# Rounds of multi-head attention and gated mixture layers with residual updates

A Trainium2 kernel in raw Bass, and a series of changes to it. Each change is traced through the code, then its result is given.

The kernel runs `LAST` = `UNITS + 3` iterations as a software pipeline: iteration `j` prepares attention for unit `j`, finishes attention and prepares the mixture for unit `j - 1`, and completes the mixture over the two iterations after that. Each iteration has eight slots; `pass1` fills the `S1` banks with scores for the row maxima, `pass2` recomputes attention scores with the negated maxima folded in as extra rows of `Qs` against rows of ones in `Ks`, and `values` accumulates in `Y`. The sync engine issues all DMA traffic, the tensor engine multiplies and transposes, the scalar engine copies and exponentiates, and the vector and GPSIMD engines handle reductions, normalisation, masks and sums. Order between engines comes from `Signal` semaphores; those that count per iteration are seeded with `first`, and `at(j, n, lag)` gives the value to wait for.

## The inputs

The reference program's inputs, by name, type and shape:

~~~text
L0_attn_a_x: float32 [8, 512, 128]
L0_attn_a_wq: float32 [128, 128]
L0_attn_a_bq: float32 [128]
L0_attn_a_wk: float32 [128, 128]
L0_attn_a_bk: float32 [128]
L0_attn_a_wv: float32 [128, 128]
L0_attn_a_bv: float32 [128]
L0_attn_a_wp: float32 [128, 128]
L0_attn_a_bp: float32 [128]
L0_attn_b_W_attn: float32 [128, 384]
L0_attn_b_b_attn: float32 [384]
L0_attn_b_W_proj: float32 [128, 128]
L0_attn_b_b_proj: float32 [128]
L0_ffn_Wq: float32 [128, 512]
L0_ffn_Wk: float32 [128, 512]
L0_ffn_Ws: float32 [128, 40]
L0_ffn_Wd: float32 [128, 40]
L0_ffn_Wv: float32 [5, 128, 64]
L0_ffn_Wo: float32 [5, 64, 128]
~~~

## The kernel

This version passes the check below. Parts that the changes do not touch are left out, as marked.

~~~python
import numpy as np
import concourse.bass as bass
from concourse import mybir
from contextlib import ExitStack
def attention_and_mixture(nc, x, wa, wp, ba, bv, bp, tab, wqk, wgv, wo, ident_in, mask_in, out):
    F32, F32R, BF = mybir.dt.float32, mybir.dt.float32r, mybir.dt.bfloat16
    ALU, ACT, AX = mybir.AluOpType, mybir.ActivationFunctionType, mybir.AxisListType
    B, T, C = x.shape
    P = 128
    NT = T // P
    ROUNDS = wa.shape[0]
    UNITS = ROUNDS * B
    LAST = UNITS + 3
    EPS = 1e-5
    HA, DA = 16, C // 16
    GA = 4
    SA = HA // GA
    SCALE_A = float(1.0 / np.sqrt(np.float32(DA)))
    SPLITS_Q = (0, 1, 0, 1, 2, 0)
    SPLITS_K = (0, 0, 1, 1, 0, 2)
    NSP = len(SPLITS_Q)
    ROWS_P1 = 96
    ROWS_P2 = ROWS_P1 + 2
    HF, DF, E = 8, 64, wo.shape[0] // 64
    GF = 2
    SF = HF // GF
    SCALE_F = float(DF) ** -0.5
    PAIRS = HF // 2
    NG = 2 * HF * E
    NX = E * DF
    ZCH = [(0, 128), (128, 256), (256, NX)]
# ... lines 32 to 36 left out
            BANKS_A1 += [[(h, 3, 0)], [(h, 2, 0), (h, 0, 384)]]
            BANKS_A2 += [[(h, 0, 0)], [(h, 1, 0), (h, 3, 384)]]
        BANKS_A1.append([(h0, 1, 0), (h1, 1, 256)])
        BANKS_A2.append([(h0, 2, 0), (h1, 2, 256)])
    NA_B = len(BANKS_A1)
    NF_B = GF * NT
    ctx = ExitStack()
    with ctx:
        def sb(name, shape, dt=F32):
            return ctx.enter_context(nc.sbuf_tensor(name, shape, dt))
        def pb(name, dt=F32):
            return ctx.enter_context(nc.psum_tensor(name, [P, 512], dt))
        class Signal:
            def __init__(self, name, per, unit=1, times=UNITS):
                self.sem = ctx.enter_context(nc.semaphore(name))
                self.per, self.unit, self.times = per, unit, times
                self.first = per * unit
            def at(self, j, n, lag=0):
                value = j * self.first + ((1 - lag) * self.per + n) * self.unit
                return min(max(value, 0), (self.times + 1) * self.first)
        ident = sb("ident", [P, P])
        identb = sb("identb", [P, P], BF)
        maskb = sb("maskb", [P, P], BF)
        wa_s = sb("wa_s", [P, 5, C])
        wp_s = sb("wp_s", [P, C])
        bp_s = sb("bp_s", [P, C])
        ba_s = sb("ba_s", [P, 4])
        bv_s = sb("bv_s", [P, C])
        tab_s = sb("tab_s", [P, 2, T])
        xl = sb("xl", [P, NT, C])
        xr = sb("xr", [P, NT, C])
        xn = sb("xn", [P, NT, C])
        xnT = sb("xnT", [C, T])
# ... lines 70 to 74 left out
        parts = sb("parts", [P, 2, 3, T], BF)
        Qs = sb("Qs", [ROWS_P2, HA, T], BF)
        Ks = sb("Ks", [ROWS_P2, HA, T], BF)
        Vs = sb("Vs", [P, NT, HA, DA + 1])
        nmaxA = sb("nmaxA", [P, HA, NT])
        nmb = sb("nmb", [P, 2, GA, NT], BF)
        mrowA = sb("mrowA", [2 * GA * NT, P], BF)
        PT = sb("PT", [P, 2, NA_B, 512])
# ... lines 83 to 106 left out
        Z = sb("Z", [P, NT, E, DF])
        ztmp = sb("ztmp", [P, 2, NT, E, DF])
        maskf = ztmp[:, 0, 0, 0:2, :].rearrange("p a b -> p (a b)")
        VBUF = 4
        vtmp = ztmp[:, :, :, :, :].rearrange("p b t e d -> p (b t e d)")[:, 0:VBUF * HF * DF].rearrange(
            "p (j h d) -> p j h d", j=VBUF, h=HF)
        ZT = parts[:, :, :, :].rearrange("p q c t -> p (q c t)").bitcast(F32).rearrange("p (c t) -> p c t", c=3)
        S1 = [pb("S1a"), pb("S1b"), pb("S1c")]
        S2 = [pb("S2a"), pb("S2b")]
        Y = pb("Y")
# ... lines 117 to 131 left out
        N_BANKS = [NA_B] * SA + [NF_B] * SF
        NS = SA + SF
        STEPS = NA_B
        F_STEPS = [(6, 8), (6, 9), (7, 6), (7, 8)]
        V_STEPS = [(s, b) for s, bs in ((1, (8, 9)), (2, (1, 3, 5, 8)), (3, (0, 2, 4, 7)), (4, (0, 1, 3, 4, 5, 6, 7)),
# ... lines 137 to 139 left out
        AHEAD = 2
        BEFORE2 = [sum(N_BANKS[:s]) for s in range(NS)]
        BEFORE1 = [sum(N_BANKS[i % NS] for i in range(AHEAD, AHEAD + s)) for s in range(NS)]
        m0_filled = Signal("m0_filled", len(M0_USES), times=LAST)
        m0_drained = Signal("m0_drained", len(M0_USES), times=LAST)
        m1_filled = Signal("m1_filled", len(M1_USES), times=LAST)
        m1_drained = Signal("m1_drained", len(M1_USES), times=LAST)
        s1_filled = Signal("s1_filled", N1, times=LAST)
        s1_read = Signal("s1_read", SA * NA_B, times=LAST)
        s2_filled = Signal("s2_filled", N1, times=LAST)
        exps_done = Signal("exps_done", N1, times=LAST)
        y_filled = Signal("y_filled", NS, times=LAST)
        y_copied = Signal("y_copied", NS, times=LAST)
        NSET = 6
        consts_loaded = Signal("consts_loaded", NSET, 16)
        x_copied = Signal("x_copied", B, 16)
        consts_cast = Signal("consts_cast", 2)
        dve_init = Signal("dve_init", 6)
        xlA_loaded = Signal("xlA_loaded", 1, 16)
        xrA_loaded = Signal("xrA_loaded", 3, 16)
        xrF_loaded = Signal("xrF_loaded", 1, 16)
        resA_stored = Signal("resA_stored", 1, 16)
        resF_stored = Signal("resF_stored", 1, 16)
        wa_loaded = Signal("wa_loaded", 4, 16)
        scattered = Signal("scattered", 2 * NSP, 16)
        rowsA_in = Signal("rowsA_in", 2 * SA, 16)
        maxF_ready = Signal("maxF_ready", SF * NF_B)
        expF_done = Signal("expF_done", SF * NF_B)
        resA_ready = Signal("resA_ready", 1)
        resF_ready = Signal("resF_ready", 1)
# ... lines 170 to 194 left out
        def bank(use):
            return M0 if use in M0_USES else M1
        def is_full(use):
            return (m0_filled if use in M0_USES else m1_filled).sem
        def is_free(use):
            return (m0_drained if use in M0_USES else m1_drained).sem
        def filled(k, use, lag=0):
            uses, signal = (M0_USES, m0_filled) if use in M0_USES else (M1_USES, m1_filled)
            return signal.sem, signal.at(k, uses.index(use) + 1, lag)
        def drained(k, use, lag=0):
            uses, signal = (M0_USES, m0_drained) if use in M0_USES else (M1_USES, m1_drained)
            return signal.sem, signal.at(k, uses.index(use) + 1, lag)
        def free_for(k, use, lag=0):
            uses, signal = (M0_USES, m0_drained) if use in M0_USES else (M1_USES, m1_drained)
            return signal.sem, signal.at(k, uses.index(use), lag)
        def s1_free(k, n):
            if n <= 0:
                return (s1_read.sem, s1_read.at(k, n, 0))
            slot = max(i for i in range(NS) if BEFORE1[i] < n)
            group, b = (slot + AHEAD) % NS, n - BEFORE1[slot]
            if group >= SA:
                return expF_done.sem, expF_done.at(k, (group - SA) * NF_B + b, 2)
            done = sum(N_BANKS[(i + AHEAD) % NS] for i in range(slot) if (i + AHEAD) % NS < SA) + b
            return s1_read.sem, s1_read.at(k, done)
        def parts_of(j):
            return dict(a=0 <= j - 1 < UNITS, f=0 <= j - 2 < UNITS, f_end=0 <= j - 3 < UNITS, a_prep=0 <= j < UNITS,
                        f_prep=0 <= j - 1 < UNITS)
        block = ctx.enter_context(nc.Block())
        @block.sync
        def _(sp):
            for s in (xlA_loaded, xrA_loaded, xrF_loaded, resA_stored, resF_stored, wa_loaded, scattered,
                      rowsA_in):
                sp.sem_inc(s.sem, s.first)
            for b in range(B):
                sp.dma_start(out[b], x[b]).then_inc(x_copied.sem, 16)
            sp.dma_start(ident[:, :], ident_in).then_inc(consts_loaded.sem, 16)
            sp.dma_start(maskf, mask_in).then_inc(consts_loaded.sem, 16)
            sp.dma_start(wqk_s[:, :], wqk).then_inc(consts_loaded.sem, 16)
            sp.dma_start(wgv_s[:, :], wgv).then_inc(consts_loaded.sem, 16)
            sp.dma_start(wo_s[:, 0:2, :], wo[0:256, :].rearrange("(c p) n -> p c n", p=P)).then_inc(consts_loaded.sem, 16)
            sp.dma_start(wo_s[0:NX - 256, 2, :], wo[256:NX, :]).then_inc(consts_loaded.sem, 16)
            sp.wait_ge(x_copied.sem, 16 * B)
            sp.wait_ge(dve_init.sem, dve_init.per)
            def stream(u):
                return out[u % B].rearrange("(t p) c -> p t c", p=P)
            def iteration(j, a, f, f_end, a_prep, f_prep):
                def rows(group):
                    sp.wait_ge(*drained(j, f"rows{group}"))
                    for i in range(2):
                        sp.dma_start(Qs[ROWS_P1 + i:ROWS_P1 + i + 1, GA * group:GA * group + GA, :],
                                     mrowA[i * GA * NT:(i + 1) * GA * NT, :]).then_inc(rowsA_in.sem, 16)
                if f_end:
                    sp.wait_ge(resA_ready.sem, resA_ready.at(j, 1, 2))
                    sp.dma_start(xr[:, :, :], stream(j - 3)).then_inc(xrF_loaded.sem, 16)
                if a:
                    rows(1)
                if a_prep:
                    sp.wait_ge(xnA_ready.sem, xnA_ready.at(j, 1, 1))
                    sp.wait_ge(resF_stored.sem, resF_stored.at(j, 1, 4))
                    sp.dma_start(xl[:, :, :], stream(j)).then_inc(xlA_loaded.sem, 16)
                    sp.wait_ge(*drained(j, "A v", 1))
                    for dst, src in ((wa_s, wa), (ba_s, ba), (bv_s, bv), (tab_s, tab)):
                        dst = dst[:, :] if len(dst.shape) == 2 else dst[:, :, :]
                        sp.dma_start(dst, src[j // B]).then_inc(wa_loaded.sem, 16)
                if a:
                    rows(2)
                if f_end:
                    sp.wait_ge(resF_ready.sem, resF_ready.at(j, 1, 3))
                    sp.dma_start(stream(j - 3), res[:, :, :]).then_inc(resF_stored.sem, 16)
                if a:
                    sp.wait_ge(resF_ready.sem, resF_ready.at(j, 1, 3))
                    sp.wait_ge(resA_ready.sem, resA_ready.at(j, 1, 2))
                    sp.dma_start(xr[:, :, :], stream(j - 1)).then_inc(xrA_loaded.sem, 16)
                    sp.dma_start(wp_s[:, :], wp[(j - 1) // B]).then_inc(xrA_loaded.sem, 16)
                    sp.dma_start(bp_s[:, :], bp[(j - 1) // B]).then_inc(xrA_loaded.sem, 16)
                    rows(3)
                if a_prep:
                    sp.wait_ge(s2_filled.sem, s2_filled.at(j, BEFORE2[SA]))
                    for qk, (dst, order) in enumerate(((Qs, SPLITS_Q), (Ks, SPLITS_K))):
                        sp.wait_ge(part2_ready.sem, part2_ready.at(j, qk + 1))
                        for r in range(NSP):
                            sp.dma_start(dst[DA * r:DA * r + DA, :, :],
                                         parts[:, qk, order[r], :]).then_inc(scattered.sem, 16)
                if a:
                    sp.wait_ge(resA_ready.sem, resA_ready.at(j, 1, 1))
                    sp.dma_start(stream(j - 1), res[:, :, :]).then_inc(resA_stored.sem, 16)
                if a_prep:
                    rows(0)
            for j in range(LAST):
                iteration(j, **parts_of(j))
            sp.wait_ge(resF_stored.sem, resF_stored.at(UNITS - 1, 1))
        @block.tensor
        def _(pe):
            for s in (m0_filled, m1_filled, s1_filled, s2_filled, y_filled):
                pe.sem_inc(s.sem, s.first)
            pe.wait_ge(consts_loaded.sem, 16 * NSET)
            pe.wait_ge(dve_init.sem, dve_init.per)
            pe.wait_ge(consts_cast.sem, consts_cast.per)
            def iteration(j, a, f, f_end, a_prep, f_prep):
                def skip(use):
                    pe.wait_ge(*free_for(j, use))
                    pe.sem_inc(is_full(use), 1)
                    pe.sem_inc(is_free(use), 1)
                def pass1(slot, b):
                    group, n = (slot + AHEAD) % NS, BEFORE1[slot] + b + 1
# ... lines 300 to 315 left out
                    if group < SA:
                        for h, qt, col in BANKS_A1[b]:
                            hh, keys = GA * group + h, (qt + 1) * P
                            nc.tensor.matmul(t[:, col:col + keys], Qs[0:ROWS_P1, hh, qt * P:keys],
                                             Ks[0:ROWS_P1, hh, 0:keys], start=True, stop=False)
                            last = nc.tensor.matmul(t[:, col + qt * P:col + keys], identb[:, :], maskb[:, :],
                                                    start=False, stop=True)
                        last.then_inc(s1_filled.sem, 1)
                    else:
                        pair, qt = group - SA, b // GF
                        for h in range(GF):
                            own = slice(DF * h, DF * h + DF)
                            nc.tensor.matmul(S1[(n - 1 + h) % len(S1)][:, :], Qf[own, pair, qt * P:qt * P + P],
                                             Kf[own, pair, :], start=True, stop=True).then_inc(s1_filled.sem, 1)
                def pass2(slot, b):
                    n = BEFORE2[slot] + b + 1
                    t = S2[(n - 1) % len(S2)]
                    if not (a if slot < SA else f):
                        if b == 0:
                            pe.wait_ge(exps_done.sem, exps_done.at(j, n - 1))
                            pe.sem_inc(s2_filled.sem, N_BANKS[slot])
                            pe.sem_inc(exps_done.sem, N_BANKS[slot])
                        return
                    if b == 0 and slot < SA:
                        pe.wait_ge(rowsA_in.sem, rowsA_in.at(j, 2 * slot + 2, 1))
                    pe.wait_ge(exps_done.sem, exps_done.at(j, n - len(S2)))
                    if slot < SA:
                        for h, kt, col in BANKS_A2[b]:
                            hh = GA * slot + h
                            last = nc.tensor.matmul(t[:, col:col + T - kt * P], Ks[0:ROWS_P2, hh, kt * P:kt * P + P],
                                                    Qs[0:ROWS_P2, hh, kt * P:T], start=True, stop=True)
                    else:
                        pe.wait_ge(expF_done.sem, expF_done.at(j, NF_B * (slot - SA) + b + 1, 2))
                        for kt in range(NT):
                            last = nc.tensor.transpose(t[:, kt * P:kt * P + P], Pq[:, slot % 2, b, kt * P:kt * P + P],
                                                       ident[:, :])
                    last.then_inc(s2_filled.sem, 1)
                def has_values(slot):
                    return f_end if slot == 0 else a if slot <= SA else f
                def values(slot, kt):
                    group = (slot - 1) % NS
                    if not has_values(slot):
                        if kt == 0:
                            pe.wait_ge(y_copied.sem, y_copied.at(j, slot))
                            pe.sem_inc(y_filled.sem, 1)
                            pe.sem_inc(y_copied.sem, 1)
                        return
                    if kt == 0:
                        pe.wait_ge(y_copied.sem, y_copied.at(j, slot))
                    if group < SA:
                        through = max(b for b in range(NA_B) if any(t <= kt for _, t, _ in BANKS_A2[b]))
                        pe.wait_ge(masked.sem, masked.at(j, NA_B * group + through + 1, 1))
                        if kt == 0:
# ... lines 369 to 384 left out
                    if kt == NT - 1:
                        last.then_inc(y_filled.sem, 1)
                def rows(group):
                    use = f"rows{group}"
                    if not (a_prep if group == 0 else a):
                        return skip(use)
                    pe.wait_ge(*free_for(j, use))
                    t = bank(use)
                    pe.wait_ge(nmb_ready.sem, nmb_ready.at(j, group + 1, 1 if group else 0))
                    nc.tensor.transpose(t[:, :].bitcast(BF)[0:2 * GA * NT, 0:P],
                                        nmb[:, :, :, :].rearrange("p j h t -> p (j h t)"),
                                        identb[:, :]).then_inc(is_full(use), 1)
# ... lines 397 to 418 left out
                def a_project(use):
# ... lines 420 to 426 left out
                    w = ("A q", "A qp", "A k", "A kp").index(use)
                    nc.tensor.matmul(t[:, :], wa_s[:, w, :], xnT[:, :], start=True, stop=True).then_inc(is_full(use), 1)
                def a_project_values():
                    if not a_prep:
                        return skip("A v")
                    pe.wait_ge(*free_for(j, "A v"))
                    t = bank("A v")
                    for i in range(NT):
                        last = nc.tensor.matmul(t[:, i * C:(i + 1) * C], xnT[:, i * P:(i + 1) * P], wa_s[:, 4, :],
                                                start=True, stop=True)
                    last.then_inc(is_full("A v"), 1)
                def a_y_transposes():
                    if not a:
                        return skip("A yNT")
                    pe.wait_ge(*drained(j, f"YT{SA - 1}"))
                    pe.wait_ge(*free_for(j, "A yNT"))
                    t = bank("A yNT")
                    for i in range(NT):
                        last = nc.tensor.transpose(t[:, i * P:(i + 1) * P], yN[:, i, :], ident[:, :])
                    last.then_inc(is_full("A yNT"), 1)
                def a_output():
                    if not a:
                        return skip("A out")
                    pe.wait_ge(xrA_loaded.sem, xrA_loaded.at(j, 3, 1))
                    pe.wait_ge(*drained(j, "A yNT"))
                    pe.wait_ge(*free_for(j, "A out"))
                    t = bank("A out")
                    for i in range(NT):
                        last = nc.tensor.matmul(t[:, i * C:(i + 1) * C], yT[:, i * P:(i + 1) * P], wp_s[:, :],
                                                start=True, stop=True)
                    last.then_inc(is_full("A out"), 1)
                def f_project(p):
                    for i, use in enumerate((f"F q{p}", f"F k{p}")):
                        if not f_prep:
                            skip(use)
                            continue
                        pe.wait_ge(*free_for(j, use))
                        t = bank(use)
                        w0 = i * HF * DF + p * P
                        nc.tensor.matmul(t[:, :], wqk_s[:, w0:w0 + P], xnT[:, :], start=True,
                                         stop=True).then_inc(is_full(use), 1)
                def f_gates(i):
                    use = f"F gate{i}"
                    if not f_prep:
                        return skip(use)
                    pe.wait_ge(*free_for(j, use))
                    if i == 0:
                        pe.wait_ge(*drained(j, "F xnT"))
                    t = bank(use)
                    nc.tensor.matmul(t[:, 0:NG + NX], xnT[:, i * P:(i + 1) * P], wgv_s[:, :],
                                     start=True, stop=True).then_inc(is_full(use), 1)
                def z_transposes(c):
                    use = f"ZT{c}"
                    if not f_end:
                        return skip(use)
                    if c == 0:
                        pe.wait_ge(z_acc.sem, z_acc.at(j, HF - 1, 3))
                    lo, hi = ZCH[c]
                    pe.wait_ge(*free_for(j, use))
                    t = bank(use)
                    for i in range(NT):
                        zi = Z[:, i, :, :].rearrange("p e d -> p (e d)")
                        last = nc.tensor.transpose(t[0:hi - lo, i * P:(i + 1) * P], zi[:, lo:hi], ident[:, :])
                    last.then_inc(is_full(use), 1)
                def f_output():
# ... lines 492 to 497 left out
                    for i in range(NT):
                        for c, (lo, hi) in enumerate(ZCH):
                            last = nc.tensor.matmul(t[:, i * C:(i + 1) * C], ZT[0:hi - lo, c, i * P:(i + 1) * P],
                                                    wo_s[0:hi - lo, c, :], start=(c == 0), stop=(c == 2))
                    last.then_inc(is_full("F out"), 1)
                for slot in range(NS):
# ... lines 504 to 549 left out
        def _(act):
            for s in (exps_done, expF_done, y_copied, part0_ready, part1_ready, sig_e):
                act.sem_inc(s.sem, s.first)
            act.wait_ge(consts_loaded.sem, 16 * NSET)
            nc.scalar.activation(identb[:, :], ident[:, :], ACT.Copy).then_inc(consts_cast.sem, 1)
            nc.scalar.activation(maskb[:, :], maskf, ACT.Copy).then_inc(consts_cast.sem, 1)
            def iteration(j, a, f, f_end, a_prep, f_prep):
                def drain(use, dst, src):
                    act.wait_ge(*filled(j, use))
                    nc.scalar.activation(dst, src, ACT.Copy).then_inc(is_free(use), 1)
# ... lines 560 to 573 left out
                def exps_f(slot, b):
                    g, n = slot + AHEAD - SA, BEFORE1[slot] + b + 1
                    qt, h = divmod(b, GF)
                    act.wait_ge(maxF_ready.sem, maxF_ready.at(j, NF_B * g + b + 1, 2))
                    if g == 0 and b == 0:
                        act.wait_ge(mix_chain.sem, mix_chain.at(j, 1, 3))
                    nc.scalar.activation(Pq[:, g % 2, b, :], S1[(n - 1) % len(S1)][:, :], ACT.Exp,
                                         bias=nmaxF[:, GF * g + h, qt:qt + 1],
                                         accum_out=denF[:, qt, GF * g + h:GF * g + h + 1]).then_inc(expF_done.sem, 1)
                def rows(group):
                    if not (a_prep if group == 0 else a):
                        return
                    act.wait_ge(rowsA_in.sem, rowsA_in.at(j, 2 * group, 1 if group else 0))
                    drain(f"rows{group}", mrowA[:, :], bank(f"rows{group}")[:, :].bitcast(BF)[0:2 * GA * NT, 0:P])
                def part0(qk):
                    act.wait_ge(rot_ready.sem, rot_ready.at(j, qk + 1))
                    if qk == 0:
                        act.wait_ge(scattered.sem, scattered.at(j, 0))
                    nc.scalar.activation(parts[:, qk, 0, :], rot, ACT.Copy).then_inc(part0_ready.sem, 1)
                def part1(qk):
                    act.wait_ge(rest1_ready.sem, rest1_ready.at(j, qk + 1))
                    nc.scalar.activation(parts[:, qk, 1, :], rot2, ACT.Copy).then_inc(part1_ready.sem, 1)
                def f_copies(p):
                    act.wait_ge(expF_done.sem, expF_done.at(j, NF_B * (p + 1), 2))
                    act.wait_ge(*filled(j, f"F q{p}"))
                    nc.scalar.activation(Qf[:, p, :], bank(f"F q{p}")[:, :], ACT.Copy,
                                         scale=SCALE_F).then_inc(is_free(f"F q{p}"), 1)
                    drain(f"F k{p}", Kf[:, p, :], bank(f"F k{p}")[:, :])
                def f_gates(i):
                    use = f"F gate{i}"
                    if i == 0:
                        act.wait_ge(v_mult.sem, v_mult.at(j, v_mult.per, 2))
                    act.wait_ge(*filled(j, use))
                    nc.scalar.activation(gate[:, :, i, :], bank(use)[:, 0:NG].rearrange("p (e g) -> p e g", e=E), ACT.Copy)
                    nc.scalar.activation(xv[:, i, :], bank(use)[:, NG:NG + NX], ACT.Copy).then_inc(is_free(use), 1)
                for slot in range(NS):
                    for b in range(STEPS):
# ... lines 611 to 647 left out
                        if at == (6, 7) and f_prep:
                            act.wait_ge(*drained(j, "F gate2"))
                            act.wait_ge(*drained(j, "F gate3"))
                            nc.scalar.activation(wv_s[:, :, :, :].rearrange("p e t h -> p (e t) h"),
                                                 gate[:, :, :, 0:HF].rearrange("p e t h -> p (e t) h"),
                                                 ACT.Exp, scale=-1.0).then_inc(sig_e.sem, 1)
            for j in range(LAST):
                iteration(j, **parts_of(j))
        @block.vector
        def _(dve):
            for s in (m0_drained, m1_drained, s1_read, maxF_ready, resA_ready, resF_ready, varA_ready, varF_ready, xnA_ready,
                      xnF_ready, rot_ready, nmb_ready, v_mult, z_mult, lnA_chain, lnF_chain, maxA_chain,
                      normA_chain, pick_chain, mix_chain):
                dve.sem_inc(s.sem, s.first)
            nc.vector.memset(Qs[:, :, :], 0.0).then_inc(dve_init.sem, 1)
            nc.vector.memset(Ks[:, :, :], 0.0).then_inc(dve_init.sem, 1)
            nc.vector.memset(Y[:, :], 0.0).then_inc(dve_init.sem, 1)
            nc.vector.memset(Vs[:, :, :, :], 1.0).then_inc(dve_init.sem, 1)
            nc.vector.memset(minus_half[:, :], -0.5).then_inc(dve_init.sem, 1)
            dve.wait_ge(dve_init.sem, 5)
            nc.vector.memset(Ks[ROWS_P1:ROWS_P2, :, :], 1.0).then_inc(dve_init.sem, 1)
            dve.wait_ge(dve_init.sem, dve_init.per)
            def iteration(j, a, f, f_end, a_prep, f_prep):
                def variances(src, chain, var_ready, lag):
                    for i in range(NT):
                        last = nc.vector.bn_stats(stats[:, i, :], src[:, i, :])
                    last.then_inc(chain.sem, 1)
                    dve.wait_ge(chain.sem, chain.at(j, 1, lag))
                    for i in range(NT):
                        last = nc.vector.bn_aggr(mv[:, i, :], stats[:, i, :])
                    last.then_inc(chain.sem, 1)
                    dve.wait_ge(chain.sem, chain.at(j, 2, lag))
                    nc.vector.tensor_scalar(var_eps[:, :], mv[:, :, 1], EPS, None, ALU.add).then_inc(var_ready.sem, 1)
                def normalise(src, rstd_ready, xn_ready, lag):
                    dve.wait_ge(rstd_ready.sem, rstd_ready.at(j, 1, lag))
                    for i in range(NT):
                        last = nc.vector.tensor_scalar(xn[:, i, :], src[:, i, :], mv[:, i, 0:1], rstd[:, i:i + 1],
                                                       ALU.subtract, ALU.mult)
                    last.then_inc(xn_ready.sem, 1)
# ... lines 687 to 700 left out
                def a_values():
                    dve.wait_ge(y_filled.sem, y_filled.at(j, SA + 1))
                    dve.wait_ge(*filled(j, "A v"))
                    nc.vector.tensor_tensor(
                        Vs[:, :, :, 0:DA], bank("A v")[:, :].rearrange("p (t h d) -> p t h d", t=NT, h=HA),
                        bv_s[:, :].rearrange("p (h d) -> p h d", h=HA).unsqueeze(1).broadcast_to([P, NT, HA, DA]),
                        ALU.add).then_inc(is_free("A v"), 1)
                def maxima(slot, b):
                    group, n = (slot + AHEAD) % NS, BEFORE1[slot] + b + 1
                    dve.wait_ge(s1_filled.sem, s1_filled.at(j, n))
                    t = S1[(n - 1) % len(S1)]
                    if group < SA:
                        segs = BANKS_A1[b]
                        h0, qt0, _ = segs[0]
                        if len(segs) == 2 and segs[1][1] == qt0:
                            last = nc.vector.tensor_reduce(nmaxA[:, GA * group + h0:GA * group + h0 + 2, qt0],
                                                           t[:, :].rearrange("p (h k) -> p h k", h=2), AX.X, ALU.max,
                                                           negate=True)
                        else:
                            for h, qt, col in segs:
                                last = nc.vector.tensor_reduce(nmaxA[:, GA * group + h, qt:qt + 1],
                                                               t[:, col:col + (qt + 1) * P], AX.X, ALU.max, negate=True)
                        last.then_inc(s1_read.sem, 1)
                    else:
                        qt, h = divmod(b, GF)
                        nc.vector.tensor_reduce(nmaxF[:, GF * (group - SA) + h, qt:qt + 1], t[:, :], AX.X, ALU.max,
                                                negate=True).then_inc(maxF_ready.sem, 1)
                def split_maxima(group, lag):
                    slot = (group - AHEAD) % NS
                    if group == 1:
                        dve.wait_ge(s1_read.sem, s1_read.at(j, SA * NA_B, 1))
                    else:
                        dve.wait_ge(s1_read.sem, s1_read.at(j, NA_B * ((group + 2) % SA + 1)))
                    before = (group - 1) % SA
                    dve.wait_ge(*filled(j, f"rows{before}", 1 if group == 1 else 0))
                    src = nmaxA[:, GA * group:GA * group + GA, :]
                    nc.vector.tensor_copy(nmb[:, 0, :, :], src).then_inc(maxA_chain.sem, 1)
                    dve.wait_ge(maxA_chain.sem, maxA_chain.at(j, group + 1, lag))
                    nc.vector.tensor_tensor(nmb[:, 1, :, :], src, nmb[:, 0, :, :], ALU.subtract).then_inc(nmb_ready.sem, 1)
                def a_norm(g):
                    dve.wait_ge(*filled(j, f"YT{g}"))
                    v = bank(f"YT{g}")[:, :].rearrange("p (t h r) -> p t h r", t=NT, h=GA)
                    nc.vector.reciprocal(recA[:, :, :], v[:, :, :, DA]).then_inc(normA_chain.sem, 1)
                    dve.wait_ge(normA_chain.sem, normA_chain.at(j, g + 1, 1))
                    nc.vector.tensor_tensor(
                        yN[:, :, GA * DA * g:GA * DA * (g + 1)].rearrange("p t (h d) -> p t h d", h=GA), v[:, :, :, 0:DA],
                        recA[:, :, :].unsqueeze(3).broadcast_to([P, NT, GA, DA]),
                        ALU.mult).then_inc(is_free(f"YT{g}"), 1)
                def a_output():
                    dve.wait_ge(outA_chain.sem, outA_chain.at(j, 1, 1))
                    dve.wait_ge(*filled(j, "A out"))
                    flat = res[:, :, :].rearrange("p t c -> p (t c)")
                    nc.vector.tensor_tensor(flat, bank("A out")[:, :], flat, ALU.add).then_inc(resA_ready.sem, 1)
                    dve.wait_ge(resA_ready.sem, resA_ready.at(j, 1, 1))
                    dve.sem_inc(is_free("A out"), 1)
# ... lines 756 to 769 left out
                def f_count(half):
                    dve.wait_ge(pick_chain.sem, pick_chain.at(j, 1, 1))
                    n = E * NT * HF
                    by = beaten_by[:, :, :, :].rearrange("p e t g -> p (e t g)")
                    beats = cmp_[:, :, :, :].rearrange("p b a g -> p (a g) b")
                    with nc.allow_low_precision(reason="counts of at most 4 are exact in bfloat16"):
                        nc.vector.tensor_reduce(by[:, n * half:n * half + n], beats[:, n * half:n * half + n, :],
                                                AX.X, ALU.add).then_inc(pick_chain.sem, 1)
# ... lines 778 to 803 left out
                def f_mix_weights():
                    dve.wait_ge(expF_done.sem, expF_done.at(j, expF_done.per, 2))
                    nc.vector.reciprocal(recF[:, :, :], denF[:, :, :]).then_inc(mix_chain.sem, 1)
                    dve.wait_ge(mix_chain.sem, mix_chain.at(j, 1, 2))
# ... lines 808 to 812 left out
                def f_mix(g, h, lag):
# ... lines 814 to 819 left out
                    if hh == 1:
                        dve.wait_ge(v_acc.sem, v_acc.at(j, v_acc.per, lag))
                    if hh > 2:
                        dve.wait_ge(z_acc.sem, z_acc.at(j, hh - 2, lag))
# ... lines 824 to 827 left out
                    if h == GF - 1:
                        dve.wait_ge(z_mult.sem, z_mult.at(j, GF * g + GF, lag))
                        dve.sem_inc(is_free(f"YT{SA + g}"), 1)
                def f_output():
                    dve.wait_ge(xrF_loaded.sem, xrF_loaded.at(j, 1, 3))
                    dve.wait_ge(resA_stored.sem, resA_stored.at(j, 1, 2))
                    dve.wait_ge(*filled(j, "F out"))
                    nc.vector.tensor_tensor(res[:, :, :].rearrange("p t c -> p (t c)"), bank("F out")[:, :],
                                            xr[:, :, :].rearrange("p t c -> p (t c)"), ALU.add).then_inc(resF_ready.sem, 1)
                    dve.wait_ge(resF_ready.sem, resF_ready.at(j, 1, 3))
                    dve.sem_inc(is_free("F out"), 1)
                for slot in range(NS):
                    nxt = (slot + 1) % NS
                    if nxt < SA and (a if nxt else a_prep):
                        split_maxima(nxt, 1 if nxt else 0)
                    for b in range(STEPS):
                        if b < N_BANKS[(slot + AHEAD) % NS] and (a if slot < 2 else f if slot < 6 else a_prep):
                            maxima(slot, b)
                        at = (slot, b)
                        if b in (1, 3) and slot in (0, 1, 6, 7) and (f if slot > 1 else f_end):
                            if (slot, b) == (6, 1):
                                f_mix_weights()
                            f_mix((slot - 2) % NS - SA, b // 2, 3 if slot < 2 else 2)
                        if at == (1, 6) and a_prep:
                            dve.wait_ge(xlA_loaded.sem, xlA_loaded.at(j, 1))
                            variances(xl, lnA_chain, varA_ready, 0)
                        if at in ((2, 6), (2, 7), (3, 5), (3, 6)) and a_prep:
                            rotate(*divmod(((2, 6), (2, 7), (3, 5), (3, 6)).index(at), 2))
                        if at == (1, 9) and a_prep:
                            normalise(xl, rstdA_ready, xnA_ready, 0)
                        if at == (5, 9) and f_prep:
                            normalise(res, rstdF_ready, xnF_ready, 1)
# ... lines 860 to 872 left out
                        if at == (2, 1) and f_end:
                            f_output()
                        if at == (5, 7) and f_prep:
                            variances(res, lnF_chain, varF_ready, 1)
                        if b == 0 and 2 <= slot < 2 + SA and a:
                            a_norm(slot - 2)
            for j in range(LAST):
                iteration(j, **parts_of(j))
        @block.gpsimd
        def _(pool):
            for s in (rstdA_ready, rstdF_ready, outA_chain, rest1_ready, part2_ready, masked, v_acc, z_acc):
                pool.sem_inc(s.sem, s.first)
            pool.wait_ge(dve_init.sem, dve_init.per)
            def iteration(j, a, f, f_end, a_prep, f_prep):
                def mask(slot, b):
                    pool.wait_ge(exps_done.sem, exps_done.at(j, BEFORE2[slot] + b + 1))
                    tiles = PT[:, slot % 2, b, :].rearrange("p (k c) -> p k c", c=P)
                    if len(BANKS_A2[b]) == 2:
                        v, pattern = tiles[:, 0::BANKS_A2[b][1][2] // P, :], [[0, 2], [1, P]]
                    else:
                        v, pattern = tiles[:, 0, :], [[1, P]]
                    last = nc.gpsimd.affine_select(out=v, in_=v, compare_op=ALU.is_ge, fill=0.0, base=0,
                                                   pattern=pattern, channel_multiplier=-1)
                    last.then_inc(masked.sem, 1)
                def deviations(var_ready, rstd_ready, lag):
                    pool.wait_ge(var_ready.sem, var_ready.at(j, 1, lag))
                    nc.gpsimd.tensor_tensor(rstd[:, :], var_eps[:, :], minus_half[:, :], ALU.pow).then_inc(rstd_ready.sem, 1)
                def rest1(qk):
                    pool.wait_ge(part0_ready.sem, part0_ready.at(j, qk + 1))
                    nc.gpsimd.tensor_tensor(rot2, rot, parts[:, qk, 0, :], ALU.subtract).then_inc(rest1_ready.sem, 1)
                def part2(qk):
                    pool.wait_ge(part1_ready.sem, part1_ready.at(j, qk + 1))
                    nc.gpsimd.tensor_tensor(parts[:, qk, 2, :], rot2, parts[:, qk, 1, :],
                                            ALU.subtract).then_inc(part2_ready.sem, 1)
                def f_value_sum(i, e):
                    if e == 0:
                        return
                    n = i * (E - 1) + e
                    pool.wait_ge(v_mult.sem, v_mult.at(j, i * E + e + 1, 2))
                    if n > 1:
                        pool.wait_ge(v_acc.sem, v_acc.at(j, n - 1, 2))
                    nc.gpsimd.tensor_tensor(Vf[:, i, :, :], Vf[:, i, :, :], vtmp[:, n % VBUF, :, :],
                                            ALU.add).then_inc(v_acc.sem, 1)
                def f_mix(g, h, lag):
                    hh = GF * g + h
                    if hh:
                        pool.wait_ge(z_mult.sem, z_mult.at(j, hh + 1, lag))
                        if hh > 1:
                            pool.wait_ge(z_acc.sem, z_acc.at(j, hh - 1, lag))
                        nc.gpsimd.tensor_tensor(Z[:, :, :, :], Z[:, :, :, :], ztmp[:, hh % 2, :, :, :],
                                                ALU.add).then_inc(z_acc.sem, 1)
                for slot in range(NS):
                    for b in range(STEPS):
# ... lines 926 to 934 left out
                        if at == (4, 8) and a:
                            pool.wait_ge(xrA_loaded.sem, xrA_loaded.at(j, 3, 1))
                            pool.wait_ge(resF_stored.sem, resF_stored.at(j, 1, 3))
                            nc.gpsimd.tensor_tensor(res[:, :, :], xr[:, :, :],
                                                    bp_s[:, :].unsqueeze(1).broadcast_to([P, NT, C]),
# ... lines 940 to 948 left out
def kernel(L0_attn_a_x, L0_attn_a_wq, L0_attn_a_bq, L0_attn_a_wk, L0_attn_a_bk, L0_attn_a_wv, L0_attn_a_bv, L0_attn_a_wp,
# ... lines 950 to 954 left out
    B, T, C = x.shape
    H, D = 16, C // 16
    plain = [h * D + d for d in range(D) for h in range(H)]
    swapped = [h * D + (d + D // 2) % D for d in range(D) for h in range(H)]
    def layout(wq, wk, wv, wp, bq, bk, bv, bp):
        w = np.stack([wq[:, plain], wq[:, swapped], wk[:, plain], wk[:, swapped], wv], 1)
        b = np.stack([bq[plain], bq[swapped], bk[plain], bk[swapped]], 1)
        return w, wp, b, np.broadcast_to(bv, (C, C)), np.broadcast_to(bp, (C, C))
# ... lines 963 to 977 left out
    E, _, DH = Wv.shape
    HE = L0_ffn_Ws.shape[1]
# ... lines 980 to 996 left out
    args = [nc.dram_tensor(f"in_{n}", v.shape, mybir.dt.from_np(v.dtype), kind="ExternalInput").ap()
            for n, v in arrays.items()]
    args.append(nc.dram_tensor("out_x", (B, T, C), mybir.dt.float32, kind="ExternalOutput").ap())
# ... lines 1000 to 1003 left out
~~~

## The check

Each version is built for the chip and then run in the instruction-level simulator with its race detector on. The run must end, and the outputs must be finite and agree with the reference within bounds. A version can fail by a data race (a PSUM bank conflict among them), a semaphore race, a deadlock, NaN or inf, wrong values, a read of memory that it has not written, or a refusal by the build. The simulator fills memory that was never written with NaN and refuses most reads of bytes that still belong to an earlier tile.

## Change 1, to the kernel above

~~~diff
--- before.py
+++ after.py
@@ -150,11 +150,12 @@
         exps_done = Signal("exps_done", N1, times=LAST)
         y_filled = Signal("y_filled", NS, times=LAST)
         y_copied = Signal("y_copied", NS, times=LAST)
-        NSET = 6
+        NSET = 2
         consts_loaded = Signal("consts_loaded", NSET, 16)
-        x_copied = Signal("x_copied", B, 16)
+        weights_loaded = Signal("weights_loaded", 4, 16)
+        ones_ready = Signal("ones_ready", 1)
         consts_cast = Signal("consts_cast", 2)
-        dve_init = Signal("dve_init", 6)
+        dve_init = Signal("dve_init", 3)
         xlA_loaded = Signal("xlA_loaded", 1, 16)
         xrA_loaded = Signal("xrA_loaded", 3, 16)
         xrF_loaded = Signal("xrF_loaded", 1, 16)
@@ -225,18 +226,12 @@
             for s in (xlA_loaded, xrA_loaded, xrF_loaded, resA_stored, resF_stored, wa_loaded, scattered,
                       rowsA_in):
                 sp.sem_inc(s.sem, s.first)
-            for b in range(B):
-                sp.dma_start(out[b], x[b]).then_inc(x_copied.sem, 16)
             sp.dma_start(ident[:, :], ident_in).then_inc(consts_loaded.sem, 16)
             sp.dma_start(maskf, mask_in).then_inc(consts_loaded.sem, 16)
-            sp.dma_start(wqk_s[:, :], wqk).then_inc(consts_loaded.sem, 16)
-            sp.dma_start(wgv_s[:, :], wgv).then_inc(consts_loaded.sem, 16)
-            sp.dma_start(wo_s[:, 0:2, :], wo[0:256, :].rearrange("(c p) n -> p c n", p=P)).then_inc(consts_loaded.sem, 16)
-            sp.dma_start(wo_s[0:NX - 256, 2, :], wo[256:NX, :]).then_inc(consts_loaded.sem, 16)
-            sp.wait_ge(x_copied.sem, 16 * B)
-            sp.wait_ge(dve_init.sem, dve_init.per)
             def stream(u):
                 return out[u % B].rearrange("(t p) c -> p t c", p=P)
+            def stream_in(u):
+                return (x if u < B else out)[u % B].rearrange("(t p) c -> p t c", p=P)
             def iteration(j, a, f, f_end, a_prep, f_prep):
                 def rows(group):
                     sp.wait_ge(*drained(j, f"rows{group}"))
@@ -251,11 +246,16 @@
                 if a_prep:
                     sp.wait_ge(xnA_ready.sem, xnA_ready.at(j, 1, 1))
                     sp.wait_ge(resF_stored.sem, resF_stored.at(j, 1, 4))
-                    sp.dma_start(xl[:, :, :], stream(j)).then_inc(xlA_loaded.sem, 16)
+                    sp.dma_start(xl[:, :, :], stream_in(j)).then_inc(xlA_loaded.sem, 16)
                     sp.wait_ge(*drained(j, "A v", 1))
                     for dst, src in ((wa_s, wa), (ba_s, ba), (bv_s, bv), (tab_s, tab)):
                         dst = dst[:, :] if len(dst.shape) == 2 else dst[:, :, :]
                         sp.dma_start(dst, src[j // B]).then_inc(wa_loaded.sem, 16)
+                if j == 0:
+                    sp.dma_start(wqk_s[:, :], wqk).then_inc(weights_loaded.sem, 16)
+                    sp.dma_start(wgv_s[:, :], wgv).then_inc(weights_loaded.sem, 16)
+                    sp.dma_start(wo_s[:, 0:2, :], wo[0:256, :].rearrange("(c p) n -> p c n", p=P)).then_inc(weights_loaded.sem, 16)
+                    sp.dma_start(wo_s[0:NX - 256, 2, :], wo[256:NX, :]).then_inc(weights_loaded.sem, 16)
                 if a:
                     rows(2)
                 if f_end:
@@ -264,7 +264,7 @@
                 if a:
                     sp.wait_ge(resF_ready.sem, resF_ready.at(j, 1, 3))
                     sp.wait_ge(resA_ready.sem, resA_ready.at(j, 1, 2))
-                    sp.dma_start(xr[:, :, :], stream(j - 1)).then_inc(xrA_loaded.sem, 16)
+                    sp.dma_start(xr[:, :, :], stream_in(j - 1)).then_inc(xrA_loaded.sem, 16)
                     sp.dma_start(wp_s[:, :], wp[(j - 1) // B]).then_inc(xrA_loaded.sem, 16)
                     sp.dma_start(bp_s[:, :], bp[(j - 1) // B]).then_inc(xrA_loaded.sem, 16)
                     rows(3)
@@ -336,6 +336,8 @@
                             pe.sem_inc(s2_filled.sem, N_BANKS[slot])
                             pe.sem_inc(exps_done.sem, N_BANKS[slot])
                         return
+                    if b == 0 and slot == 0:
+                        pe.wait_ge(ones_ready.sem, 1)
                     if b == 0 and slot < SA:
                         pe.wait_ge(rowsA_in.sem, rowsA_in.at(j, 2 * slot + 2, 1))
                     pe.wait_ge(exps_done.sem, exps_done.at(j, n - len(S2)))
@@ -471,6 +473,7 @@
                         return skip(use)
                     pe.wait_ge(*free_for(j, use))
                     if i == 0:
+                        pe.wait_ge(weights_loaded.sem, 16 * weights_loaded.per)
                         pe.wait_ge(*drained(j, "F xnT"))
                     t = bank(use)
                     nc.tensor.matmul(t[:, 0:NG + NX], xnT[:, i * P:(i + 1) * P], wgv_s[:, :],
@@ -659,13 +662,10 @@
                       xnF_ready, rot_ready, nmb_ready, v_mult, z_mult, lnA_chain, lnF_chain, maxA_chain,
                       normA_chain, pick_chain, mix_chain):
                 dve.sem_inc(s.sem, s.first)
-            nc.vector.memset(Qs[:, :, :], 0.0).then_inc(dve_init.sem, 1)
-            nc.vector.memset(Ks[:, :, :], 0.0).then_inc(dve_init.sem, 1)
+            nc.vector.memset(Qs[0:32, :, :], 0.0)
             nc.vector.memset(Y[:, :], 0.0).then_inc(dve_init.sem, 1)
             nc.vector.memset(Vs[:, :, :, :], 1.0).then_inc(dve_init.sem, 1)
             nc.vector.memset(minus_half[:, :], -0.5).then_inc(dve_init.sem, 1)
-            dve.wait_ge(dve_init.sem, 5)
-            nc.vector.memset(Ks[ROWS_P1:ROWS_P2, :, :], 1.0).then_inc(dve_init.sem, 1)
             dve.wait_ge(dve_init.sem, dve_init.per)
             def iteration(j, a, f, f_end, a_prep, f_prep):
                 def variances(src, chain, var_ready, lag):
@@ -840,6 +840,8 @@
                     nxt = (slot + 1) % NS
                     if nxt < SA and (a if nxt else a_prep):
                         split_maxima(nxt, 1 if nxt else 0)
+                    if j == 0 and slot == SA:
+                        nc.vector.memset(Ks[ROWS_P1:ROWS_P2, :, :], 1.0).then_inc(ones_ready.sem, 1)
                     for b in range(STEPS):
                         if b < N_BANKS[(slot + AHEAD) % NS] and (a if slot < 2 else f if slot < 6 else a_prep):
                             maxima(slot, b)
~~~

The change reads `x` directly for the first `B` units, loads the weights under `weights_loaded`, reduces the start-up fill to `Qs[0:32]` and moves the `Ks` ones fill behind `ones_ready`. Two things are to be checked: whether `wqk_s`, `wgv_s` and `wo_s` are read only after `weights_loaded` is complete, and whether every row of `Qs` and `Ks` that `pass1` reads has been written.

`weights_loaded` starts at 0 and takes 16 from each of four loads; `f_gates(0)` waits for 64 before it reads `wgv_s`. `f_prep` first holds at `j` = 1 and `f_end` at `j` = 3, so `f_output` reads `wo_s` behind that wait on the same queue. The `xnT` that `f_project` pairs with `wqk_s` comes from `res`, which needs `xrA_loaded.at(1, 3, 1)`. Those 128-partition loads follow the weights on all 16 DMA engines, and the Trainium skill ("DMA: Bandwidth & Descriptors") says an increment lands only after every earlier write from its engine. The weights are in place.

`bv` is broadcast to `(C, C)` and fills `bv_s` of `[P, C]`, so `C` = 128 and `DA` = 8. Six scatters write rows 0 to 47 of `Qs` and of `Ks`. The new memset covers `Qs` rows 0 to 31, `rows` writes `Qs` rows 96 and 97, and the ones fill writes `Ks` rows 96 and 97.

Rows 48 to 95 of both have no writer. `pass1` reads `Qs[0:ROWS_P1, ...]`, 96 rows, first for group 0 in slot 6 of `j` = 0, and 48 of them were never written.

Verdict: it reads memory that it has not written, or goes out of bounds.

Result: the version read memory that it had not written, or went out of bounds.

~~~text
RuntimeError: Attempt to read data for sbuf tensor Qs (id: 25) accessed memory that's partially uninitialized
~~~

## Change 2, to the kernel above

~~~diff
--- before.py
+++ after.py
@@ -150,11 +150,13 @@
         exps_done = Signal("exps_done", N1, times=LAST)
         y_filled = Signal("y_filled", NS, times=LAST)
         y_copied = Signal("y_copied", NS, times=LAST)
-        NSET = 6
+        NSET = 2
         consts_loaded = Signal("consts_loaded", NSET, 16)
-        x_copied = Signal("x_copied", B, 16)
+        weights_loaded = Signal("weights_loaded", 4, 16)
+        ones_ready = Signal("ones_ready", 1)
+        rows_zeroed = Signal("rows_zeroed", 2)
         consts_cast = Signal("consts_cast", 2)
-        dve_init = Signal("dve_init", 6)
+        dve_init = Signal("dve_init", 3)
         xlA_loaded = Signal("xlA_loaded", 1, 16)
         xrA_loaded = Signal("xrA_loaded", 3, 16)
         xrF_loaded = Signal("xrF_loaded", 1, 16)
@@ -225,18 +227,12 @@
             for s in (xlA_loaded, xrA_loaded, xrF_loaded, resA_stored, resF_stored, wa_loaded, scattered,
                       rowsA_in):
                 sp.sem_inc(s.sem, s.first)
-            for b in range(B):
-                sp.dma_start(out[b], x[b]).then_inc(x_copied.sem, 16)
             sp.dma_start(ident[:, :], ident_in).then_inc(consts_loaded.sem, 16)
             sp.dma_start(maskf, mask_in).then_inc(consts_loaded.sem, 16)
-            sp.dma_start(wqk_s[:, :], wqk).then_inc(consts_loaded.sem, 16)
-            sp.dma_start(wgv_s[:, :], wgv).then_inc(consts_loaded.sem, 16)
-            sp.dma_start(wo_s[:, 0:2, :], wo[0:256, :].rearrange("(c p) n -> p c n", p=P)).then_inc(consts_loaded.sem, 16)
-            sp.dma_start(wo_s[0:NX - 256, 2, :], wo[256:NX, :]).then_inc(consts_loaded.sem, 16)
-            sp.wait_ge(x_copied.sem, 16 * B)
-            sp.wait_ge(dve_init.sem, dve_init.per)
             def stream(u):
                 return out[u % B].rearrange("(t p) c -> p t c", p=P)
+            def stream_in(u):
+                return (x if u < B else out)[u % B].rearrange("(t p) c -> p t c", p=P)
             def iteration(j, a, f, f_end, a_prep, f_prep):
                 def rows(group):
                     sp.wait_ge(*drained(j, f"rows{group}"))
@@ -251,11 +247,16 @@
                 if a_prep:
                     sp.wait_ge(xnA_ready.sem, xnA_ready.at(j, 1, 1))
                     sp.wait_ge(resF_stored.sem, resF_stored.at(j, 1, 4))
-                    sp.dma_start(xl[:, :, :], stream(j)).then_inc(xlA_loaded.sem, 16)
+                    sp.dma_start(xl[:, :, :], stream_in(j)).then_inc(xlA_loaded.sem, 16)
                     sp.wait_ge(*drained(j, "A v", 1))
                     for dst, src in ((wa_s, wa), (ba_s, ba), (bv_s, bv), (tab_s, tab)):
                         dst = dst[:, :] if len(dst.shape) == 2 else dst[:, :, :]
                         sp.dma_start(dst, src[j // B]).then_inc(wa_loaded.sem, 16)
+                if j == 0:
+                    sp.dma_start(wqk_s[:, :], wqk).then_inc(weights_loaded.sem, 16)
+                    sp.dma_start(wgv_s[:, :], wgv).then_inc(weights_loaded.sem, 16)
+                    sp.dma_start(wo_s[:, 0:2, :], wo[0:256, :].rearrange("(c p) n -> p c n", p=P)).then_inc(weights_loaded.sem, 16)
+                    sp.dma_start(wo_s[0:NX - 256, 2, :], wo[256:NX, :]).then_inc(weights_loaded.sem, 16)
                 if a:
                     rows(2)
                 if f_end:
@@ -264,7 +265,7 @@
                 if a:
                     sp.wait_ge(resF_ready.sem, resF_ready.at(j, 1, 3))
                     sp.wait_ge(resA_ready.sem, resA_ready.at(j, 1, 2))
-                    sp.dma_start(xr[:, :, :], stream(j - 1)).then_inc(xrA_loaded.sem, 16)
+                    sp.dma_start(xr[:, :, :], stream_in(j - 1)).then_inc(xrA_loaded.sem, 16)
                     sp.dma_start(wp_s[:, :], wp[(j - 1) // B]).then_inc(xrA_loaded.sem, 16)
                     sp.dma_start(bp_s[:, :], bp[(j - 1) // B]).then_inc(xrA_loaded.sem, 16)
                     rows(3)
@@ -336,6 +337,8 @@
                             pe.sem_inc(s2_filled.sem, N_BANKS[slot])
                             pe.sem_inc(exps_done.sem, N_BANKS[slot])
                         return
+                    if b == 0 and slot == 0:
+                        pe.wait_ge(ones_ready.sem, 1)
                     if b == 0 and slot < SA:
                         pe.wait_ge(rowsA_in.sem, rowsA_in.at(j, 2 * slot + 2, 1))
                     pe.wait_ge(exps_done.sem, exps_done.at(j, n - len(S2)))
@@ -471,6 +474,7 @@
                         return skip(use)
                     pe.wait_ge(*free_for(j, use))
                     if i == 0:
+                        pe.wait_ge(weights_loaded.sem, 16 * weights_loaded.per)
                         pe.wait_ge(*drained(j, "F xnT"))
                     t = bank(use)
                     nc.tensor.matmul(t[:, 0:NG + NX], xnT[:, i * P:(i + 1) * P], wgv_s[:, :],
@@ -659,13 +663,9 @@
                       xnF_ready, rot_ready, nmb_ready, v_mult, z_mult, lnA_chain, lnF_chain, maxA_chain,
                       normA_chain, pick_chain, mix_chain):
                 dve.sem_inc(s.sem, s.first)
-            nc.vector.memset(Qs[:, :, :], 0.0).then_inc(dve_init.sem, 1)
-            nc.vector.memset(Ks[:, :, :], 0.0).then_inc(dve_init.sem, 1)
             nc.vector.memset(Y[:, :], 0.0).then_inc(dve_init.sem, 1)
             nc.vector.memset(Vs[:, :, :, :], 1.0).then_inc(dve_init.sem, 1)
             nc.vector.memset(minus_half[:, :], -0.5).then_inc(dve_init.sem, 1)
-            dve.wait_ge(dve_init.sem, 5)
-            nc.vector.memset(Ks[ROWS_P1:ROWS_P2, :, :], 1.0).then_inc(dve_init.sem, 1)
             dve.wait_ge(dve_init.sem, dve_init.per)
             def iteration(j, a, f, f_end, a_prep, f_prep):
                 def variances(src, chain, var_ready, lag):
@@ -840,6 +840,8 @@
                     nxt = (slot + 1) % NS
                     if nxt < SA and (a if nxt else a_prep):
                         split_maxima(nxt, 1 if nxt else 0)
+                    if j == 0 and slot == SA:
+                        nc.vector.memset(Ks[ROWS_P1:ROWS_P2, :, :], 1.0).then_inc(ones_ready.sem, 1)
                     for b in range(STEPS):
                         if b < N_BANKS[(slot + AHEAD) % NS] and (a if slot < 2 else f if slot < 6 else a_prep):
                             maxima(slot, b)
@@ -882,6 +884,8 @@
         def _(pool):
             for s in (rstdA_ready, rstdF_ready, outA_chain, rest1_ready, part2_ready, masked, v_acc, z_acc):
                 pool.sem_inc(s.sem, s.first)
+            for rows in (Qs, Ks):
+                nc.gpsimd.memset(rows[0:ROWS_P1, :, :], 0.0).then_inc(rows_zeroed.sem, 1)
             pool.wait_ge(dve_init.sem, dve_init.per)
             def iteration(j, a, f, f_end, a_prep, f_prep):
                 def mask(slot, b):
~~~

The change reads `x` directly for the first `B` units, loads the weights under `weights_loaded`, zeroes `Qs` and `Ks` on GPSIMD, and fills the `Ks` ones rows later. Two things are to be checked: whether the GPSIMD memsets are complete before the scatter DMAs write `Qs` and `Ks`, and whether `ones_ready` orders the fill of `Ks[ROWS_P1:ROWS_P2]` before `pass2` reads it.

The two GPSIMD memsets cover rows 0 to 95 of `Qs` and `Ks` and stand ahead of every `rest1` and `part2` on that queue. Before the first scatter the sync engine waits for `part2_ready.at(0, 1)`, the seed plus the increment of the first `part2`. The Trainium skill ("GPSIMD Engine Reference") says an instruction completes when all eight cores are done with their writes drained, and each core starts the next instruction when it has finished its share of the one before. A finished `part2` therefore means that every core has finished both memsets. The scatters come after them, although nothing waits on `rows_zeroed`.

`ones_ready` is not seeded. Its one increment comes from the vector engine's memset of `Ks` rows 96 and 97 at `j == 0`, `slot == SA`. `a` is false at `j` = 0, so `pass2` returns above the new wait for slots 0 to 3. At `j` = 1, slot 0, the tensor engine waits for 1 before it reads `Ks[0:ROWS_P2, ...]`, and later slots follow on its queue. The fill needs nothing from iteration 1, so that wait is met. These rows are disjoint from the GPSIMD rows.

Verdict: it passes the check.

Result: the version passed the check.

## Change 3, on top of change 2

~~~diff
--- before.py
+++ after.py
@@ -270,6 +270,8 @@
                     sp.dma_start(bp_s[:, :], bp[(j - 1) // B]).then_inc(xrA_loaded.sem, 16)
                     rows(3)
                 if a_prep:
+                    if j == 0:
+                        sp.wait_ge(rows_zeroed.sem, rows_zeroed.per)
                     sp.wait_ge(s2_filled.sem, s2_filled.at(j, BEFORE2[SA]))
                     for qk, (dst, order) in enumerate(((Qs, SPLITS_Q), (Ks, SPLITS_K))):
                         sp.wait_ge(part2_ready.sem, part2_ready.at(j, qk + 1))
@@ -337,8 +339,6 @@
                             pe.sem_inc(s2_filled.sem, N_BANKS[slot])
                             pe.sem_inc(exps_done.sem, N_BANKS[slot])
                         return
-                    if b == 0 and slot == 0:
-                        pe.wait_ge(ones_ready.sem, 1)
                     if b == 0 and slot < SA:
                         pe.wait_ge(rowsA_in.sem, rowsA_in.at(j, 2 * slot + 2, 1))
                     pe.wait_ge(exps_done.sem, exps_done.at(j, n - len(S2)))
@@ -474,7 +474,6 @@
                         return skip(use)
                     pe.wait_ge(*free_for(j, use))
                     if i == 0:
-                        pe.wait_ge(weights_loaded.sem, 16 * weights_loaded.per)
                         pe.wait_ge(*drained(j, "F xnT"))
                     t = bank(use)
                     nc.tensor.matmul(t[:, 0:NG + NX], xnT[:, i * P:(i + 1) * P], wgv_s[:, :],
~~~

The change makes the sync engine wait on `rows_zeroed` before the first scatter and removes the tensor engine's waits on `ones_ready` and `weights_loaded`. Two things are to be checked: whether the fill of `Ks[ROWS_P1:ROWS_P2]` is ordered before `pass2` reads those rows, and whether the loads of `wqk_s`, `wgv_s` and `wo_s` are ordered before the matmuls that read them.

The vector engine fills `Ks` rows 96 and 97 at `j` = 0, slot 4. In slot 7 the same strict FIFO queue runs `split_maxima(0, 0)`, which increments `nmb_ready`. The tensor engine's `rows(0)` transpose waits for that, the scalar engine drains it, and the sync engine then issues the two `rows(0)` DMAs. `rowsA_in` is seeded with 128, and `pass2` at `j` = 1, slot 0 waits for `rowsA_in.at(1, 2, 1)` = 160. The remaining wait already lies behind the ones fill.

The weight loads are issued at `j` = 0. Their readers need `f_prep` or `f_end`, so they start at `j` = 1. There `xnT` comes from `normalise(res, ...)`, and `res` needs `a_output`, where the tensor engine waits for `xrA_loaded.at(1, 3, 1)` = 96 against a seed of 48. Those three loads follow the weights on the sync queue and have 128 partitions, hence all 16 DMA engines. By the Trainium skill ("DMA: Bandwidth & Descriptors"), each engine's increment lands after all its earlier writes, so the weights have landed. `rows_zeroed` reaches 2 from two memsets, which releases the sync engine.

Verdict: it passes the check.

Result: the version passed the check.

## Change 4, on top of change 2

~~~diff
--- before.py
+++ after.py
@@ -270,6 +270,8 @@
                     sp.dma_start(bp_s[:, :], bp[(j - 1) // B]).then_inc(xrA_loaded.sem, 16)
                     rows(3)
                 if a_prep:
+                    if j == 0:
+                        sp.wait_ge(rows_zeroed.sem, rows_zeroed.per)
                     sp.wait_ge(s2_filled.sem, s2_filled.at(j, BEFORE2[SA]))
                     for qk, (dst, order) in enumerate(((Qs, SPLITS_Q), (Ks, SPLITS_K))):
                         sp.wait_ge(part2_ready.sem, part2_ready.at(j, qk + 1))
@@ -663,6 +665,7 @@
                       xnF_ready, rot_ready, nmb_ready, v_mult, z_mult, lnA_chain, lnF_chain, maxA_chain,
                       normA_chain, pick_chain, mix_chain):
                 dve.sem_inc(s.sem, s.first)
+            nc.vector.memset(Qs[32:64, :, :], 0.0)
             nc.vector.memset(Y[:, :], 0.0).then_inc(dve_init.sem, 1)
             nc.vector.memset(Vs[:, :, :, :], 1.0).then_inc(dve_init.sem, 1)
             nc.vector.memset(minus_half[:, :], -0.5).then_inc(dve_init.sem, 1)
~~~

The change makes the sync engine wait on `rows_zeroed` before the first scatter and adds a vector-engine memset of `Qs[32:64]` at start-up. Two things are to be checked: whether the scatter DMAs into `Qs` are ordered after the vector memset, and whether that memset is ordered against the GPSIMD memset of `Qs[0:ROWS_P1]`.

The vector memset of `Qs[32:64, :, :]` is the first memset on its queue and carries no increment. The scatters wait for `part2_ready`, and `part2` follows `part1`, `rest1` and `part0` in turn; `part0` waits for `rot_ready`, which the vector engine raises from `rotate`, far behind the memset on a strict FIFO queue. The new wait `sp.wait_ge(rows_zeroed.sem, rows_zeroed.per)` adds the two GPSIMD memsets. The scatters into rows 0 to 47 therefore come after both engines' fills.

Between the fills themselves, GPSIMD clears `rows[0:ROWS_P1, :, :]`, rows 0 to 95 of `Qs`, right after its `sem_inc` loop and ahead of its wait on `dve_init`. The vector engine clears rows 32 to 63 right after its own `sem_inc` loop, with no wait in front. `rows_zeroed` is raised by GPSIMD but awaited only by the sync engine.

Rows 32 to 63 of `Qs` thus have two writers on two engines with no semaphore between them. Both store 0.0 and the scatters follow both, so a chip would end with the same bytes; the write against write still breaks the detector's rule.

Verdict: it fails with a data race.

Result: the version failed with a data race.

~~~text
RaceCondition: Single-core race (core 0)
WRITE(Qs) without proper synchronization with prior op WRITE(Qs) which is Pool instruction #5, but this WRITE is only synchronized with Pool instructions through #4.
Prior Instruction I-24744 :  PL Memset out=[dt.bfloat16@Qs_set:[[8192, 96], [1, 8192]]] mode=Const constant=0  update:S[rows_zeroed]++1
Current Instruction I-19176 : DVE Memset out=[dt.uint32@Qs_set+131072:[[4096, 32], [1, 4096]]] mode=Const constant=0 
~~~
